# A change to a kernel

A Trainium2 kernel in raw Bass. Each change is traced through the code before it is run; then its result is given, and at the end why.

## The inputs

The reference program's inputs, by name, type and shape:

~~~text
x: float32 [6250, 256]
src: int32 [206250]
dst: int32 [206250]
L0_gnn_W: float32 [256, 64]
L0_gnn_Wl: float32 [4, 64]
L0_gnn_Wr: float32 [4, 64]
L0_gnn_b: float32 [64]
L0_mix_t: float32 [4]
L0_mix_w_qkv: float32 [256, 384]
L0_mix_mem_kv: float32 [2, 4, 32, 4]
L0_mix_w_out: float32 [128, 256]
L0_mix_b_out: float32 [256]
L0_mix_g_out: float32 [256]
L0_mix_g_pre: float32 [256]
L0_ffn_router_w: float32 [8, 256]
L0_ffn_w1: float32 [8, 256, 256]
L0_ffn_b1: float32 [8, 256]
L0_ffn_w2: float32 [8, 256, 256]
L0_ffn_b2: float32 [8, 256]
~~~

## The kernel

This version passes the check below. Parts that the changes do not touch are left out, as marked.

~~~python
import concourse.bass as bass
from concourse import mybir
from contextlib import ExitStack
ALU = mybir.AluOpType
ACT = mybir.ActivationFunctionType
AX = mybir.AxisListType
F32 = mybir.dt.float32
I32 = mybir.dt.int32
U32 = mybir.dt.uint32
P = 128
LN_EPS = 1e-5
TINY = 1e-12
ROW_BITS = 7
NODE_BITS = 13
PAD_NODE = (1 << NODE_BITS) - 1
KEY_BASE = 0x20000000
def make_plan(levels):
    plan = []
    for k in range(1, ROW_BITS + 1):
        plan += [("plain", "A", k, j) for j in range(k - 1, -1, -1)]
    for k in range(ROW_BITS + 1, levels + 1):
        plan.append(("enter", "B", k, k - 1))
        plan += [("plain", "B", k, j) for j in range(k - 2, ROW_BITS - 1, -1)]
        plan.append(("enter", "A", k, ROW_BITS - 1))
        plan += [("plain", "A", k, j) for j in range(ROW_BITS - 2, -1, -1)]
    return plan
def inner(x, w, part):
    v = x[:, part[0]:part[1], :].rearrange("p t (g b l) -> p (t g) b l", b=2, l=w)
    return v[:, :, 0, :], v[:, :, 1, :]
def directed(x, w, a, d, part):
    v = x[:, part[0]:part[1], :].rearrange("p t (g d a b l) -> p (t g) d a b l", d=2, a=a, b=2, l=w)
    return v[:, :, d, :, 0, :], v[:, :, d, :, 1, :]
def outer(x, u, nb):
    n = nb // (2 * u) * (2 * u)
    pairs = []
    if n:
        v = x[:, 0:n, :].rearrange("p (q b u) m -> p q b (u m)", b=2, u=u)
        pairs.append((v[:, :, 0, :], v[:, :, 1, :]))
    left = nb - n - u
    if left > 0:
        pairs.append((x[:, n:n + left, :], x[:, n + u:nb, :]))
        return pairs, (n + left, n + u)
    return pairs, (n, nb)
# ... lines 44 to 58 left out
        def pick(x, d):
            v = x[:, 0:12, :].rearrange("p (q d b) m -> p q d b m", d=2, b=2)
            return v[:, :, d, 0, :], v[:, :, d, 1, :]
# ... lines 62 to 68 left out
def run(eng, n, unroll, head, body):
    end = head + (n - head) // unroll * unroll
    for i in range(head):
        body(i, i % unroll)
    if end > head:
        with eng.Fori(0, (end - head) // unroll) as turn:
            for u in range(unroll):
                body(turn * unroll + (head + u), (head + u) % unroll)
    for i in range(end, n):
        body(i, i % unroll)
def after(eng, sem, i, lag, per=1):
    if isinstance(i, int) and i < lag:
        return
    eng.wait_ge(sem, (i - lag + 1) * per)
def bcast(ap, axis, n):
    v = ap.unsqueeze(axis)
    shape = list(v.shape)
    shape[axis] = n
    return v.broadcast_to(shape)
def gps_layer(nc, x, src, dst, W, Wl, Wr, gnn_b, w_qkv, mem_kv, w_out, b_out, g_out, g_pre,
              router_w, w1, b1, w2, b2, out):
    N, D = x.shape
    E = src.shape[0]
    HD, C = Wl.shape
    _, MH, MD, MEM = mem_kv.shape
    HID = MH * MD
    NE, _, F = w1.shape
    T = -(-N // P)
    TAIL = N - (T - 1) * P
    SCALE = float(MD) ** -0.5
    KC = D // P
    TS = 7
    NS = T // TS
    HALFT = TS * P // 2
    assert T == TS * NS and HID == P and D == HD * C and F == D
    BLK = P * P
    NB = -(-E // BLK)
    LEVELS = (NB * BLK - 1).bit_length()
    assert NB == 13 and LEVELS == 18 and N <= PAD_NODE
    FULL = (NB - 1) * BLK
    ROWS = (E - FULL) // P
    REST = E - FULL - ROWS * P
    HALVES = ((0, 8), (8, NB))
    GT = 2
    GE = GT * P
    RING = 8
    HOTS = 8
    NG = (E + T * (GE - 1)) // GE
    GW = C + HD
    RW = D + HD
    GC = -(-NG // P)
    assert RING % HOTS == 0 and NB * BLK - E >= GE
    plan = make_plan(LEVELS)
    enters = [(n, s) for n, s in enumerate(plan) if s[0] == "enter"]
    table_d = nc.dram_tensor("gather_table", (T * P, GW), F32).ap()
    sorted_d = nc.dram_tensor("sorted_edges", (NB * BLK * 2,), F32).ap()
    groups_d = nc.dram_tensor("group_table", (2, P * GC), I32).ap()
    bases_d = nc.dram_tensor("group_bases", (P * GC,), F32).ap()
    with ExitStack() as ctx:
        def sb(name, shape, dt=F32):
            return ctx.enter_context(nc.sbuf_tensor(name, shape, dt))
        def sem(name):
            return ctx.enter_context(nc.semaphore(name))
        ps = ctx.enter_context(nc.psum_tensor("ps", [P, 8, 512], F32))
        ident = sb("ident", [P, P])
        ones = sb("ones", [P, P])
        lane = sb("lane", [P, P])
        lane_i = sb("lane_i", [P, P], I32)
        row_i = sb("row_i", [P, 1], I32)
# ... lines 138 to 145 left out
        tmpT = sb("tmpT", [P, T])
        el_all = sb("el_all", [P, T, HD + 1])
        big = sb("big", [P, T * RW])
        kv = big[:, 0:T * 2 * HID].rearrange("p (t c) -> p t c", t=T)
        att = big[:, 0:T * D].rearrange("p (t c) -> p t c", t=T)
        acc = big[:, :].rearrange("p (t c) -> p t c", t=T)
        n_sort = NB * P
        A_Q, A_TB = 0, T * HID
        A_E = A_TB + T * GW
        A_K = A_E + 2 * n_sort
        A_END1 = A_K + 3 * n_sort
        A_W1, A_W2 = 0, NE * KC * F
        A_Y = A_W2 + NE * KC * D
        A_H = A_Y + 2 * KC * TS * P
        A_X = A_H + 2 * KC * TS * P
        A_END2 = A_X + 2 * TS * D
        A_G = A_K
# ... lines 163 to 176 left out
        spare = arena[:, A_END1:A_END2]
        stats = spare[:, 0:T * 6].rearrange("p (t s) -> p t s", t=T)
        wT = spare[0:C, T * 6:T * 6 + KC * P].rearrange("p (k n) -> p k n", k=KC)
        b1_r = spare[0:NE * KC, T * 6 + KC * P:T * 6 + (KC + 1) * P]
        gpre_r = spare[0:KC, T * 6 + (KC + 1) * P:T * 6 + (KC + 2) * P]
        junk = spare[:, 0:NB * P // 2].bitcast(mybir.dt.bfloat16).rearrange("p (t l) -> p t l", t=NB)
        bases = spare[:, 0:P * GC]
        assert P * GC <= A_END2 - A_END1 and A_G + GT * (RING * GW + (HOTS + 2) * P + 2 * RW) <= A_END1
        wcat = sb("wcat", [P, KC, GW + HD + 3 * HID])
        CQ = GW + HD
        wlr = sb("wlr", [2 * HD, C])
        wlrT = sb("wlrT", [C, 2 * HD])
        gpre_t = sb("gpre_t", [P, KC])
        wout_s = sb("wout_s", [P, D])
        rows_b = sb("rows_b", [P, 2, D])
        gnnb_t = sb("gnnb_t", [P, C])
        mk_t = sb("mk_t", [P, 2, MEM])
        rw_s = sb("rw_s", [NE, D])
        rwT = sb("rwT", [P, KC, NE])
        b1_t = sb("b1_t", [P, NE, KC])
        b2_s = sb("b2_s", [NE, D])
        xn = [sb(f"xn{i}", [P, D]) for i in range(2)]
        xnT = [sb(f"xnT{i}", [P, KC, P]) for i in range(2)]
        kmx = sb("kmx", [P, 4])
        kmaxp = sb("kmaxp", [P, P])
        kdiag, kmaxb = xn[1][:, 0:P], xn[1][:, P:2 * P]
        mexp = sb("mexp", [P, MEM])
        memT = sb("memT", [MEM, 2, P])
        ctxm = sb("ctxm", [P, P])
        mixw = sb("mixw", [P, D])
        qst = sb("qst", [P, 2, T * MH])
        qT = xnT[0][:, 0, :], xnT[1][:, 0, :]
        sq = xn[0]
        ss = sb("ss", [P, T])
        cnt = sb("cnt", [P, T])
        starts = sb("starts", [P, T + 1])
        gtab = sb("gtab", [P, 4, T])
        gsel = spare[:, 0:GC * T].rearrange("p (g t) -> p g t", g=GC)
        gidx = sb("gidx", [P, GC])
        gsum = sb("gsum", [P, 4, GC])
        gout = sb("gout", [P, 2, GC], I32)
        nthr = sb("nthr", [P, T])
        DLAG, PLAG = 5, 1
        trow = sb("trow", [3, P * GC + RING], I32)
        kd = [sb(f"kd{i}", [P, GT, 2]) for i in range(RING)]
        def ring(start, n, width):
            return [arena[:, start + i * GT * width:start + (i + 1) * GT * width].rearrange("p (c w) -> p c w", c=GT) for i in range(n)]
        gat = ring(A_G, RING, GW)
        hot = ring(A_G + RING * GT * GW, HOTS, P)
        hotT = ring(A_G + RING * GT * GW + HOTS * GT * P, 2, P)
        wx = ring(A_G + RING * GT * GW + (HOTS + 2) * GT * P, 2, RW)
        loc = [sb(f"loc{i}", [P, GT]) for i in range(2)]
        zed = [sb(f"zed{i}", [P, 3, GT * HD]) for i in range(2)]
        den = sb("den", [P, 2, TS * HD])
        st2 = sb("st2", [P, TS, 6])
        mv2 = sb("mv2", [P, TS, 2])
        ln2 = sb("ln2", [P, 3, TS])
        rt = sb("rt", [P, 6, TS * NE])
        top = sb("top", [P, TS, 8])
        topi = sb("topi", [P, TS, 8], U32)
        topf = sb("topf", [P, TS, 8])
        rs = sb("rs", [P, 4, TS])
        comb = [sb(f"comb{i}", [P, TS, NE]) for i in range(2)]
        combT = arena[0:NE, A_X:A_X + TS * P].rearrange("p (t n) -> p t n", t=TS)
        turned = ps[:, 0:4, :].rearrange("p a (b m) -> p (a b) m", m=P)[:, 0:NB, :]
        s_const = sem("s_const")
        s_pad = sem("s_pad")
        s_w = sem("s_w")
        s_xl = sem("s_xl")
        s_edges = sem("s_edges")
        s_step = sem("s_step")
        s_once = sem("s_once")
        s_aonce = sem("s_aonce")
        s_xn = sem("s_xn")
        s_xTp = sem("s_xTp")
        s_xT = sem("s_xT")
        s_proj = sem("s_proj")
        s_kv = sem("s_kv")
        s_base = sem("s_base")
        s_tab = sem("s_tab")
        s_ksub = sem("s_ksub")
        s_kexp = sem("s_kexp")
        s_qTp = sem("s_qTp")
        s_qT = sem("s_qT")
        s_mixp = sem("s_mixp")
        s_soft = sem("s_soft")
        s_scaled = sem("s_scaled")
        s_arow = sem("s_arow")
        s_key = sem("s_key")
        s_cnt = sem("s_cnt")
        s_turned = sem("s_turned")
        s_right = sem("s_right")
        s_gtd = sem("s_gtd")
        s_row = sem("s_row")
        s_srt = sem("s_srt")
        s_zero = sem("s_zero")
        s_first = sem("s_first")
        s_kd = [sem(f"s_kd{i}") for i in range(RING)]
        s_gat = [sem(f"s_gat{i}") for i in range(RING)]
        s_loc = sem("s_loc")
        s_hot = sem("s_hot")
        s_hTp = sem("s_hTp")
        s_hT = sem("s_hT")
        s_el = sem("s_el")
        s_z = sem("s_z")
        s_e = sem("s_e")
        s_wx = sem("s_wx")
        s_agg = sem("s_agg")
        s_acc = sem("s_acc")
        s_ew = sem("s_ew")
        s_pd = sem("s_pd")
        s_pa = sem("s_pa")
        s_pp = sem("s_pp")
        s_yin = sem("s_yin")
        s_carry = sem("s_carry")
        s_carry_pool = sem("s_carry_pool")
        s_carry_sp = sem("s_carry_sp")
        s_h = sem("s_h")
        s_g = sem("s_g")
        s_y = sem("s_y")
        s_moe = sem("s_moe")
        s_out = [sem("s_out0"), sem("s_out1")]
        block = ctx.enter_context(nc.Block())
        at = {}
        def sl(i, n=1):
            return slice(i, i + n) if isinstance(i, int) else bass.ds(i, n)
        NW = 16
        FIRST = 1
        assert RING * GE <= FIRST * BLK
        EARLY = 30
        LATE = [(EARLY, 39), (39, T)]
        COUNTS = [0, 0, 13, 8, 12, 16]
        assert sum(COUNTS) == T
        CTX = [(0, 21), (21, T)]
        ROWS_AT = 6
        CHUNKS = [(0, 11), (11, 24), (24, 38), (38, T)]
        assert (LEVELS - ROW_BITS) == ROWS_AT + len(CHUNKS) + 1
        PD = ["den", "rden", "avg", "bias", "neg", "elu", "x2", "stats", "mv", "rstd", "nmr", "lmax", "lsub", "lsum",
              "lrec", "prob", "top", "topi", "topf", "psum", "pmax", "prec", "w", "eq1", "c1", "eq2", "c2", "comb"] + [f"b2{u}" for u in range(4)]
        PA = ["eexp", "sd", "y"] + [f"yT{t}" for t in range(TS)] + ["lexp", "cTa", "cTb"]
        PP = [f"yTp{t}" for t in range(TS)] + ["logits", "cTpa", "cTpb"] + [f"b2p{u}" for u in range(4)]
        def count(names, st, name):
            return st * len(names) + names.index(name) + 1
        UNITS = [(0, 2), (2, 4), (4, 6), (6, 7)]
        NU = len(UNITS)
        def gathered(g, u):
            return (g - u) * (16 * GT // RING) + 16 * GT
        def loaded(g, u):
            return (g - u) * (16 // RING) + 16
        def blocks_of(eng, row, g):
            return nc.values_load_multi_w_load_instructions(
                trow[row:row + 1, sl(g, RING)], engines=[eng.engine], min_val=0, max_val=T - 1,
                skip_runtime_bounds_check_because="DVE clamps the block to T - 1 where it works the table out, and the rest of the row is zero")[1]
        @block.vector
        def _(dve):
            n = [0]
            def step(ins, name=None):
                ins.then_inc(s_step, 1)
                n[0] += 1
                if name:
                    at[name] = n[0]
                dve.wait_ge(s_step, n[0])
            dve.wait_ge(s_const, 4)
            step(dve.memset(eps_t[:, :], LN_EPS))
            step(dve.memset(ctxm[:, :], 0.0))
            step(dve.tensor_copy(lane[:, :], lane_i[:, :]))
            step(dve.tensor_scalar(nthr[:, :], lane[:, 0:T], -float(P), 0.5, ALU.mult, ALU.add))
            step(dve.tensor_reduce(sign7[:, :], ident[:, :].rearrange("p (a b) -> p a b", b=2)[:, :, 1], AX.X, ALU.add))
            step(dve.tensor_scalar(sign7[:, :], sign7[:, :], 2.0, -1.0, ALU.mult, ALU.add))
            step(dve.memset(el_all[:, :, HD:HD + 1], 1e30), "const")
            dve.wait_ge(s_once, 1)
            small = ps[:, 4, :]
            dve.tensor_copy(wT[:, :, :], small[0:C, 0:KC * P].rearrange("p (k n) -> p k n", k=KC))
            dve.tensor_copy(wlrT[:, :], small[0:C, KC * P:KC * P + 2 * HD])
            o = KC * P + 2 * HD
            dve.tensor_copy(rwT[:, :, :], small[:, o:o + KC * NE].rearrange("p (k e) -> p k e", k=KC))
            o += KC * NE
# ... lines 354 to 358 left out
            dve.wait_ge(s_once, 2)
            step(dve.tensor_copy(wcat[:, :, C:CQ], ps[:, 5, 0:KC * 2 * HD].rearrange("p (k h) -> p k h", k=KC)), "wcat")
            dve.wait_ge(s_xl, 16 * 5)
            for t in range(T):
# ... lines 363 to 377 left out
            def attention(level, place):
# ... lines 379 to 415 left out
                if piece == (6, 2):
# ... lines 417 to 423 left out
                    step(dve.tensor_copy(rowf[:, :], row_i[:, :]))
                    step(dve.tensor_scalar(gidx[:, :], lane[:, 0:GC], rowf[:, 0:1], None, ALU.add))
                    before = gsel[:, :, :]
                    step(dve.tensor_tensor(before, bcast(gtab[:, 2, :], 1, GC), bcast(gidx[:, :], 2, T), ALU.is_le))
                    step(dve.tensor_reduce(gsum[:, 0, :], before, AX.X, ALU.add))
                    step(dve.tensor_tensor(before, before, bcast(gtab[:, 1, :], 1, GC), ALU.mult))
                    step(dve.tensor_reduce(gsum[:, 1, :], before, AX.X, ALU.add))
                    step(dve.tensor_tensor(before, bcast(gtab[:, 2, :], 1, GC), bcast(gidx[:, :], 2, T), ALU.is_le))
                    step(dve.tensor_tensor(before, before, bcast(gtab[:, 0, :], 1, GC), ALU.mult))
                    step(dve.tensor_reduce(gsum[:, 2, :], before, AX.X, ALU.add))
                    step(dve.tensor_tensor(gidx[:, :], gidx[:, :], gsum[:, 1, :], ALU.subtract))
# ... lines 435 to 449 left out
            m, cur, done, entries = 1, 0, [1, 1], 0
            for kind, side, k, j in plan:
                a, b = keys[cur], keys[1 - cur]
                if (k, j) == (ROW_BITS, ROW_BITS - 1):
                    dve.wait_ge(s_key, m)
                    dve.tensor_scalar(b, a, sign7[:, 0:1], None, ALU.mult).then_inc(s_key, 1)
                    m += 1
                    done, cur = [m, m], 1 - cur
                    a, b = b, a
                if kind == "plain" and j >= 2 * ROW_BITS:
                    dve.wait_ge(s_key, m)
                    reads, lone = outer(a, 1 << (j - 2 * ROW_BITS), NB)
                    for (al, ah), (bl, bh) in zip(reads, outer(b, 1 << (j - 2 * ROW_BITS), NB)[0]):
                        dve.tensor_tensor(bl, al, ah, ALU.min).then_inc(s_key, 1)
                        dve.tensor_tensor(bh, al, ah, ALU.max).then_inc(s_key, 1)
                        m += 2
                    dve.tensor_copy(b[:, lone[0]:lone[1], :], a[:, lone[0]:lone[1], :]).then_inc(s_key, 1)
                    m += 1
                    done = [m, m]
                elif kind == "plain":
                    w = 1 << (j if side == "A" else j - ROW_BITS)
                    for h, part in enumerate(HALVES):
                        dve.wait_ge(s_key, done[h])
                        if side == "A" and k < ROW_BITS:
                            views = [(directed(a, w, 1 << (k - 1 - j), d, part), directed(b, w, 1 << (k - 1 - j), d, part), d) for d in range(2)]
                        else:
                            views = [(inner(a, w, part), inner(b, w, part), 1)]
                        for (al, ah), (bl, bh), up in views:
                            dve.tensor_tensor(bl, al, ah, ALU.min if up else ALU.max).then_inc(s_key, 1)
                            dve.tensor_tensor(bh, al, ah, ALU.max if up else ALU.min).then_inc(s_key, 1)
                            m += 2
                        done[h] = m
                else:
                    parts = ((0, NB),) if side == "B" and k > 2 * ROW_BITS else HALVES
                    for h, part in enumerate(parts):
                        entries += 1
                        dve.wait_ge(s_right, entries)
                        pairs, lone = enter_pairs(k, part, NB) if side == "B" else ([(lambda v: inner(v, P // 2, part), 0)], None)
                        for pick, sign in pairs:
                            left, rite, (bl, bh) = pick(turned)[0], pick(right)[1], pick(b)
                            for o_, op in ((bl, ALU.min), (bh, ALU.max)):
                                if sign == 0:
                                    dve.tensor_tensor(o_, left, rite, op).then_inc(s_key, 1)
                                else:
                                    x0, x1 = (left, rite) if sign > 0 else (rite, left)
                                    dve.scalar_tensor_tensor(out=o_, in0=x0, scalar=-1.0, in1=x1, op0=ALU.mult, op1=op).then_inc(s_key, 1)
                                m += 1
                        if lone:
                            dve.tensor_scalar(b[:, lone[0]:lone[1], :], turned[:, lone[0]:lone[1], :], float(lone[2]), None, ALU.mult).then_inc(s_key, 1)
                            m += 1
                        done[h] = m
                    if len(parts) == 1:
                        done = [m, m]
                cur = 1 - cur
                if side == "A" and k > ROW_BITS:
                    attention(k - ROW_BITS - 1, ROW_BITS - 1 - j)
                at[(kind, side, k, j)] = (list(done), cur)
            dve.wait_ge(s_key, m)
            dve.wait_ge(s_cnt, T)
            for name, r in (("pair0", slice(0, FIRST)), ("pair", slice(FIRST, NB))):
                res, tmp = keys[cur][:, r, :], keys[1 - cur][:, r, :]
                step(dve.tensor_scalar(tmp.bitcast(I32), res.bitcast(I32), NODE_BITS, PAD_NODE, ALU.logical_shift_right, ALU.bitwise_and))
                step(dve.tensor_scalar(pair[:, r, :, 1].bitcast(I32), res.bitcast(I32), PAD_NODE, None, ALU.bitwise_and))
                step(dve.tensor_copy(pair[:, r, :, 0], tmp.bitcast(I32)), name)
            dve.wait_ge(s_row, 64)
            home = [None]
            def logit(g, u, part):
                par = u % 2
                zz = [zed[par][:, k_, :].rearrange("p (c h) -> p c h", c=GT) for k_ in range(3)]
                pz = ps[:, 2 + par, 0:GT * (HD + 1)].rearrange("p (c h) -> p c h", c=GT)
                if part == 0:
                    dve.wait_ge(s_el, g + 1)
                    dve.wait_ge(s_gat[u], gathered(g, u))
                    dve.tensor_tensor(zz[0], pz[:, :, 0:HD], gat[u][:, :, C:GW], ALU.add).then_inc(s_z, 1)
                if part == 1:
                    dve.wait_ge(s_z, g * 3 + 1)
                    dve.scalar_tensor_tensor(out=zz[1], in0=zz[0], scalar=0.2, in1=zz[0], op0=ALU.mult, op1=ALU.max).then_inc(s_z, 1)
                if part == 2:
                    dve.wait_ge(s_z, g * 3 + 2)
                    dve.tensor_tensor(zz[2], pz[:, :, HD:HD + 1].broadcast_to([P, GT, HD]), zz[1], ALU.min).then_inc(s_z, 1)
            def one_hot(g, u):
                dve.wait_ge(s_loc, g + 1)
                after(dve, s_agg, g, HOTS)
                dve.tensor_tensor(hot[u % HOTS][:, :, :], bcast(lane[:, :], 1, GT), bcast(loc[u % 2][:, :], 2, P), ALU.is_equal).then_inc(s_hot, 1)
            def weigh(g, u):
                par = u % 2
                dve.wait_ge(s_e, g + 1)
                e4 = bcast(wx[par][:, :, D:RW], 3, C)
                x4 = bcast(gat[u][:, :, 0:C], 2, HD)
                dve.tensor_tensor(wx[par][:, :, 0:D].rearrange("p c (h d) -> p c h d", h=HD), x4, e4, ALU.mult).then_inc(s_wx, 1)
            def add_up(g, par, b):
                dve.wait_ge(s_agg, g + 1)
                if isinstance(g, int) and g == 0:
                    dve.wait_ge(s_zero, 2)
                after(dve, s_acc, g, 1)
                dve.tensor_tensor(acc[:, bass.ds(b, 1), :], ps[:, 4 + par:5 + par, 0:RW], acc[:, bass.ds(b, 1), :], ALU.add).then_inc(s_acc, 1)
            def group(g, u):
                now = g if isinstance(g, int) else NG // 2
                thinks = 2 <= now < NG + 2
                if u == 0:
                    home[0] = blocks_of(dve, 1, g)
                if thinks:
                    logit(g - 2, (u - 2) % RING, 0)
                if now < NG:
                    one_hot(g, u)
                if thinks:
                    logit(g - 2, (u - 2) % RING, 1)
                if 5 <= now < NG + 5:
                    add_up(g - 5, (u - 5) % 2, home[0][u])
                if thinks:
                    logit(g - 2, (u - 2) % RING, 2)
                if 3 <= now < NG + 3:
                    weigh(g - 3, (u - 3) % RING)
            run(dve, NG, RING, RING, group)
            for g in range(NG, NG + 5):
                group(g, g % RING)
            dve.wait_ge(s_acc, NG)
            def did(ins, st, name, plain=False):
                ins.then_inc(s_pd, 1)
                dve.wait_ge(s_pd, count(PD, st, name))
                if plain:
                    dve.sem_inc(s_carry, 1)
            def prepare(st, par, e):
                accs = acc[:, sl(st * TS, TS), :]
                rows = base[:, sl(st * TS, TS), :]
                m4 = mid.rearrange("p t (h d) -> p t h d", h=HD)
                dn = [den[:, k_, :].rearrange("p (t h) -> p t h", t=TS) for k_ in range(2)]
                r = [rt[:, k_, :].rearrange("p (t e) -> p t e", t=TS) for k_ in range(6)]
                lg = ps[:, 6, 0:TS * NE].rearrange("p (t e) -> p t e", t=TS)
                if e == 0:
                    did(dve.tensor_scalar(dn[0], accs[:, :, D:RW], TINY, None, ALU.max), st, "den")
                    did(dve.reciprocal(dn[1], dn[0]), st, "rden")
                    after(dve, s_yin, st, 1)
                    did(dve.tensor_tensor(m4, accs[:, :, 0:D].rearrange("p t (h d) -> p t h d", h=HD), bcast(dn[1], 3, C), ALU.mult), st, "avg")
                if e == 1:
                    m3 = mid.rearrange("p t (h d) -> p (t h) d", h=HD)
                    did(dve.tensor_tensor(m3, m3, bcast(gnnb_t[:, :], 1, TS * HD), ALU.add), st, "bias")
                    did(dve.tensor_scalar(low, mid, 0.0, None, ALU.min), st, "neg")
                    dve.wait_ge(s_pa, count(PA, st, "eexp"))
                    did(dve.scalar_tensor_tensor(out=mid, in0=mid, scalar=0.0, in1=low, op0=ALU.max, op1=ALU.add), st, "elu")
                    did(dve.scalar_tensor_tensor(out=rows, in0=mid, scalar=-1.0, in1=rows, op0=ALU.add, op1=ALU.add), st, "x2")
                if e == 2:
                    for t in range(TS):
                        ins = dve.bn_stats(st2[:, t, :], base[:, sl(st * TS + t), :])
                    did(ins, st, "stats", True)
                    for t in range(TS):
                        ins = dve.bn_aggr(mv2[:, t, :], st2[:, t, :])
                    did(ins, st, "mv")
                    dve.wait_ge(s_pa, count(PA, st, "sd"))
                    did(dve.reciprocal(ln2[:, 1, :], ln2[:, 0, :]), st, "rstd")
                    did(dve.scalar_tensor_tensor(out=ln2[:, 2, :], in0=mv2[:, :, 0], scalar=-1.0, in1=ln2[:, 1, :], op0=ALU.mult, op1=ALU.mult), st, "nmr")
                if e == 5:
                    dve.wait_ge(s_pp, count(PP, st, "logits"))
                    did(dve.tensor_reduce(rs[:, 0, :], lg, AX.X, ALU.max), st, "lmax")
                    did(dve.tensor_tensor(r[0], lg, bcast(rs[:, 0, :], 2, NE), ALU.subtract), st, "lsub")
                if e == 6:
                    dve.wait_ge(s_pa, count(PA, st, "lexp"))
                    did(dve.tensor_reduce(rs[:, 1, :], r[1], AX.X, ALU.add), st, "lsum")
                    did(dve.reciprocal(rs[:, 2, :], rs[:, 1, :]), st, "lrec")
                    did(dve.tensor_tensor(r[2], r[1], bcast(rs[:, 2, :], 2, NE), ALU.mult), st, "prob", True)
                    for t in range(TS):
                        ins = dve.max(top[:, t, :], r[2][:, t, :])
# ... lines 612 to 618 left out
                    did(dve.reciprocal(rs[:, 0, :], rs[:, 3, :]), st, "prec")
                    did(dve.tensor_tensor(top[:, :, 2:4], top[:, :, 0:2], bcast(rs[:, 0, :], 2, 2), ALU.mult), st, "w")
                    for c, (q0, q1) in enumerate((("eq1", "c1"), ("eq2", "c2"))):
                        did(dve.tensor_tensor(r[3 + c], bcast(lane[:, 0:NE], 1, TS), topf[:, :, c:c + 1].broadcast_to([P, TS, NE]), ALU.is_equal), st, q0)
                        did(dve.tensor_tensor(r[3 + c], r[3 + c], top[:, :, 2 + c:3 + c].broadcast_to([P, TS, NE]), ALU.mult), st, q1)
                    did(dve.tensor_tensor(comb[par][:, :, :], r[3], r[4], ALU.add), st, "comb")
# ... lines 625 to 631 left out
            def gather_in(st, par, e, u):
                unit = (st * NE + e) * NU + u
                dve.wait_ge(s_y, unit + 1)
                if not (isinstance(unit, int) and unit < NU):
                    dve.wait_ge(s_moe, unit - NU + 1)
                t0, t1 = UNITS[u]
                for t in range(t0, t1):
                    tok = base[:, sl(st * TS + t), :]
                    ins = dve.scalar_tensor_tensor(out=tok, in0=ps[:, 4 + u % 2:5 + u % 2, (t - t0) * D:(t - t0 + 1) * D],
                                                   scalar=comb[par][:, t, e:e + 1], in1=tok, op0=ALU.mult, op1=ALU.add)
                ins.then_inc(s_moe, 1)
            def supertile(st, par, last=False):
                for e in range(NE):
                    if not last:
                        prepare(st + 1, 1 - par, e)
                    for u in range(NU):
                        gather_in(st, par, e, u)
# ... lines 649 to 653 left out
        def _(pe):
# ... lines 655 to 659 left out
            o = KC * P
            pe.transpose(small[0:C, o:o + 2 * HD], wlr[:, :], ident[0:2 * HD, 0:2 * HD])
            o += 2 * HD
            for k in range(KC):
                pe.transpose(small[:, o:o + NE], rw_s[:, k * P:k * P + P], ident[0:NE, 0:NE])
# ... lines 665 to 669 left out
            for k in range(KC):
                ins = pe.matmul(ps[:, 5, k * 2 * HD:(k + 1) * 2 * HD], wT[:, k, :], wlrT[:, :], start=True, stop=True)
            ins.then_inc(s_once, 1)
            pe.wait_ge(s_step, at["wcat"])
            def turn_x(i, u):
                pe.wait_ge(s_xn, i + 1)
                after(pe, s_xT, i, 2)
                for k in range(KC):
                    ins = pe.transpose(ps[:, 4 + u, k * P:k * P + P], xn[u][:, k * P:k * P + P], ident[:, :])
                ins.then_inc(s_xTp, 1)
            def project(i, u):
                pe.wait_ge(s_xT, i + 1)
                after(pe, s_kv, i, 2)
                for k in range(KC):
                    ins = pe.matmul(ps[:, 6 + u, 0:CQ + 3 * HID], xnT[u][:, k, :], wcat[:, k, :], start=(k == 0), stop=(k == KC - 1))
                ins.then_inc(s_proj, 1)
            def tile(i, u):
                turn_x(i, u)
                if not (isinstance(i, int) and i == 0):
                    project(i - 1, 1 - u)
            run(pe, EARLY, 2, 4, tile)
            def turn_q(t):
                if t >= 2:
                    pe.wait_ge(s_qT, t - 1)
                pe.transpose(ps[:, 6 + t % 2, 0:P], q_all[:, t, :], ident[:, :]).then_inc(s_qTp, 1)
            def mix(t):
                pe.wait_ge(s_qT, t + 1)
                if t >= 2:
                    pe.wait_ge(s_arow, t - 1)
                pe.matmul(ps[:, 4 + t % 2, 0:D], qT[t % 2], mixw[:, :], start=True, stop=False)
                pe.matmul(ps[:, 4 + t % 2, 0:D], ones[0:1, :], rows_b[0:1, 0, :], start=False, stop=True).then_inc(s_mixp, 1)
# ... lines 701 to 751 left out
            def turn_hot(g, u):
                par = u % 2
                pe.wait_ge(s_hot, g + 1)
                after(pe, s_hT, g, 2)
                for c in range(GT):
                    ins = pe.transpose(ps[:, par, c * P:c * P + P], hot[u % HOTS][:, c, :], ident[:, :])
                ins.then_inc(s_hTp, 1)
            def aggregate(g, u):
                par = u % 2
                pe.wait_ge(s_wx, g + 1)
                after(pe, s_acc, g, 2)
                for c in range(GT):
                    ins = pe.matmul(ps[:, 4 + par, 0:RW], hot[u % HOTS][:, c, :], wx[par][:, c, :], start=(c == 0), stop=(c == GT - 1))
                ins.then_inc(s_agg, 1)
            home = [None]
            def spread_el(g, u, b):
                par = u % 2
                pe.wait_ge(s_hT, g + 1)
                after(pe, s_z, g, 2, 3)
                for c in range(GT):
                    ins = pe.matmul(ps[:, 2 + par, c * (HD + 1):(c + 1) * (HD + 1)], hotT[par][:, c, :],
                                    el_all[:, bass.ds(b, 1), :].rearrange("p a h -> p (a h)"), start=True, stop=True)
                ins.then_inc(s_el, 1)
            def group(g, u):
                now = g if isinstance(g, int) else NG // 2
                if u == 0:
                    home[0] = blocks_of(pe, 2, g)
                if 4 <= now < NG + 4:
                    aggregate(g - 4, (u - 4) % RING)
                if 1 <= now < NG + 1:
                    spread_el(g - 1, (u - 1) % RING, home[0][u])
                if now < NG:
                    turn_hot(g, u)
# ... lines 785 to 787 left out
            def prepare(st, par, e):
                if e == 4:
                    pe.wait_ge(s_pa, count(PA, st, "y"))
                    after(pe, s_pd, st, 1, len(PD))
                    for t in range(TS):
                        if t >= 2:
# ... lines 794 to 819 left out
            def hidden(st, par, e):
                for f in range(KC):
                    for c in range(2):
                        bank = (st * NE + e) * 4 + f * 2 + c
                        after(pe, s_g, bank, 4)
                        for k in range(KC):
                            ins = pe.matmul(ps[:, f * 2 + c, 0:HALFT], w1_s[:, e, k, f * P:f * P + P],
                                            yT[par][:, k, c * HALFT:(c + 1) * HALFT], start=(k == 0), stop=(k == KC - 1))
                        ins.then_inc(s_h, 1)
            def outward(st, par, e):
                pe.wait_ge(s_g, (st * NE + e) * 4 + 4)
                for u, (t0, t1) in enumerate(UNITS):
                    unit = (st * NE + e) * NU + u
                    after(pe, s_moe, unit, 2)
                    for t in range(t0, t1):
                        for k in range(KC):
                            ins = pe.matmul(ps[:, 4 + u % 2, (t - t0) * D:(t - t0 + 1) * D], hT[e % 2][:, k, t * P:t * P + P],
                                            w2_s[:, e, k, :], start=(k == 0), stop=(k == KC - 1))
                    ins.then_inc(s_y, 1)
            def supertile(st, par, last=False):
                for e in range(NE):
                    if not last:
                        prepare(st + 1, 1 - par, e)
                    if e < NE - 1:
                        hidden(st, par, e + 1)
                    elif not last:
                        hidden(st + 1, 1 - par, 0)
                    outward(st, par, e)
# ... lines 848 to 856 left out
        def _(act):
# ... lines 858 to 862 left out
            def normalise(i, u):
                after(act, s_xTp, i, 2)
                after(act, s_base, i, 2)
                act.activation(xn[u][:, :], base[:, i, :] if isinstance(i, int) else base[:, sl(i), :].rearrange("p a c -> p (a c)"),
                               ACT.Identity, bias=nmr[:, sl(i)], scale=rstd[:, sl(i)]).then_inc(s_xn, 1)
            def copy_xT(i, u):
                act.wait_ge(s_xTp, i + 1)
                after(act, s_proj, i, 2)
                act.activation(xnT[u][:, :, :], ps[:, 4 + u, 0:D].rearrange("p (k n) -> p k n", k=KC), ACT.Copy).then_inc(s_xT, 1)
            def store(i, u):
                act.wait_ge(s_proj, i + 1)
                proj = ps[:, 6 + u:7 + u, :]
                act.activation(tb[:, sl(i), :], proj[:, :, 0:GW], ACT.Copy)
                act.activation(el_all[:, sl(i), 0:HD], proj[:, :, GW:CQ], ACT.Copy)
                act.activation(q_all[:, sl(i), :], proj[:, :, CQ:CQ + HID], ACT.Copy, scale=rsc[:, sl(i)])
                act.activation(kv[:, sl(i), :], proj[:, :, CQ + HID:CQ + 3 * HID], ACT.Copy, scale=rsc[:, sl(i)]).then_inc(s_kv, 1)
            def tile(i, u):
                now = i if isinstance(i, int) else T // 2
                if now < T:
                    normalise(i, u)
                if 1 <= now < T + 1:
                    copy_xT(i - 1, 1 - u)
                if 2 <= now:
                    store(i - 2, u)
            run(act, EARLY, 2, 2, tile)
            def count_sources(blocks):
                for b in blocks:
                    if b:
                        act.wait_ge(s_cnt, b)
                    act.activation(junk, src_i, ACT.Sign, bias=nthr[:, b:b + 1], accum_out=cnt[:, b:b + 1]).then_inc(s_cnt, 1)
            def copy_qT(t):
                act.wait_ge(s_qTp, t + 1)
                if t >= 2:
                    act.wait_ge(s_mixp, t - 1)
                act.activation(qT[t % 2], ps[:, 6 + t % 2, 0:P], ACT.Copy).then_inc(s_qT, 1)
            def row(t):
                act.wait_ge(s_mixp, t + 1)
                act.activation(att[:, t, :], ps[:, 4 + t % 2, 0:D], ACT.Copy)
                if t:
                    act.wait_ge(s_arow, t)
                act.activation(sq[:, :], ps[:, 4 + t % 2, 0:D], ACT.Square, accum_out=ss[:, t:t + 1]).then_inc(s_arow, 1)
            def attention(piece):
                if piece < len(LATE):
                    t0, t1 = LATE[piece]
                    for t in range(t0, t1 + 2 * (t1 == T)):
                        tile(t, t % 2)
                if piece == 2:
                    act.wait_ge(s_step, at["nkmx"])
                    act.activation(mexp[:, :], mk_t[:, 0, :], ACT.Exp, bias=kmx[:, 2:3]).then_inc(s_aonce, 1)
                if piece == 3:
                    for c in range(NS):
                        act.wait_ge(s_ksub, c + 1)
                        kc = kv[:, TS * c:TS * c + TS, 0:HID]
                        act.activation(kc, kc, ACT.Exp).then_inc(s_kexp, 1)
                if piece == 4:
                    act.wait_ge(s_soft, 1)
                    act.activation(q_all[:, :, :], q_all[:, :, :], ACT.Exp).then_inc(s_aonce, 1)
                if 0 <= piece - ROWS_AT < len(CHUNKS):
                    t0, t1 = CHUNKS[piece - ROWS_AT]
                    for t in range(t0, t1):
                        copy_qT(t)
                        if t > t0:
                            row(t - 1)
                    row(t1 - 1)
                    act.wait_ge(s_arow, t1)
                    act.activation(ss[:, t0:t1], ss[:, t0:t1], ACT.Sqrt, scale=1.0 / D).then_inc(s_aonce, 1)
            act.wait_ge(s_edges, 96)
            turns = 0
            counted = 0
            for i, (_, side, k, j) in enters:
                parts = ((0, NB),) if side == "B" and k > 2 * ROW_BITS else HALVES
                for part in parts:
                    turns += 2 // len(parts)
                    act.wait_ge(s_turned, turns)
                    pairs = enter_pairs(k, part, NB)[0] if side == "B" else [(lambda v: inner(v, P // 2, part), 0)]
                    for pick, _ in pairs:
                        ins = act.activation(pick(right)[1], pick(turned)[1], ACT.Copy)
                    ins.then_inc(s_right, 1)
                if side == "A":
                    level = k - ROW_BITS - 1
                    attention(level)
                    if level < len(COUNTS):
                        count_sources(range(counted, counted + COUNTS[level]))
                        counted += COUNTS[level]
            kept = CHUNKS[-1][0] * D
            for n_, (c0, c1) in enumerate(((0, kept), (kept, T * RW))):
                act.wait_ge(s_scaled, 3 * (len(CHUNKS) - 1 + n_))
                act.activation(big[:, c0:c1], ones[:, 0:1].broadcast_to([P, c1 - c0]), ACT.Copy, scale=0.0).then_inc(s_zero, 1)
            def load_expert(e):
                if e == 0:
                    act.wait_ge(s_tab, 16)
                    act.wait_ge(s_qTp, T)
                act.dma_start(w1_s[:, e, :, :], w1[e].rearrange("(k p) f -> p k f", p=P)).then_inc(s_ew, 16)
                act.dma_start(w2_s[:, e, :, :], w2[e].rearrange("(k p) f -> p k f", p=P)).then_inc(s_ew, 16)
            def weights(g, u):
                par = u % 2
                act.wait_ge(s_z, g * 3 + 3)
                after(act, s_agg, g, 2)
                act.activation(wx[par][:, :, D:RW], zed[par][:, 2, :].rearrange("p (c h) -> p c h", c=GT), ACT.Exp).then_inc(s_e, 1)
            def copy_hot(g, u):
                par = u % 2
                act.wait_ge(s_hTp, g + 1)
                after(act, s_el, g, 2)
                act.activation(hotT[par][:, :, :], ps[:, par, 0:GT * P].rearrange("p (c n) -> p c n", c=GT), ACT.Copy).then_inc(s_hT, 1)
            def locate(g, u):
                act.wait_ge(s_kd[u], loaded(g, u))
                after(act, s_hot, g, 2)
                act.activation(loc[u % 2][:, :], kd[u][:, :, 0], ACT.Identity, bias=bases[:, sl(g)]).then_inc(s_loc, 1)
            def group(g, u):
                now = g if isinstance(g, int) else NG // 2
                if now < NG:
                    locate(g, u)
                if 1 <= now < NG + 1:
                    copy_hot(g - 1, (u - 1) % RING)
                if 3 <= now < NG + 3:
                    weights(g - 3, (u - 3) % RING)
                if isinstance(g, int) and g < NE:
                    load_expert(g)
            assert NE <= RING
            act.wait_ge(s_row, 64)
            run(act, NG, RING, RING, group)
            for g in range(NG, NG + 3):
                group(g, g % RING)
            def did(ins):
                ins.then_inc(s_pa, 1)
            def prepare(st, par, e):
                if e == 1:
                    act.wait_ge(s_pd, count(PD, st, "neg"))
                    did(act.activation(low, low, ACT.Exp))
                if e == 2:
                    act.wait_ge(s_pd, count(PD, st, "mv"))
                    did(act.activation(ln2[:, 0, :], mv2[:, :, 1], ACT.Sqrt, bias=eps_t[:, 0:1]))
                if e == 3:
                    act.wait_ge(s_pd, count(PD, st, "nmr"))
                    for t in range(TS):
                        ins = act.activation(mid[:, t:t + 1, :], base[:, sl(st * TS + t), :], ACT.Identity, bias=ln2[:, 2, t:t + 1], scale=ln2[:, 1, t:t + 1])
                    did(ins)
                if e == 4:
                    for t in range(TS):
                        act.wait_ge(s_pp, count(PP, st, f"yTp{t}"))
                        did(act.activation(yT[par][:, :, t * P:t * P + P], ps[:, 6 + t % 2, 0:D].rearrange("p (k n) -> p k n", k=KC), ACT.Copy))
                if e == 5:
                    act.wait_ge(s_pd, count(PD, st, "lsub"))
                    did(act.activation(rt[:, 1, :], rt[:, 0, :], ACT.Exp))
                if e == 7:
                    act.wait_ge(s_pp, count(PP, st, "cTpa"))
                    did(act.activation(combT[:, 0:4, :], ps[0:NE, 7, :].rearrange("p (t n) -> p t n", t=4), ACT.Copy))
                    act.wait_ge(s_pp, count(PP, st, "cTpb"))
                    did(act.activation(combT[:, 4:TS, :], ps[0:NE, 6, 0:(TS - 4) * P].rearrange("p (t n) -> p t n", t=TS - 4), ACT.Copy))
            def gelus(st, par, e):
                last_unit = (st * NE + e - 1) * NU
                if not (isinstance(last_unit, int) and last_unit <= 0):
                    act.wait_ge(s_y, last_unit)
                for f in range(KC):
                    for c in range(2):
                        act.wait_ge(s_h, (st * NE + e) * 4 + f * 2 + c + 1)
                        act.activation(hT[e % 2][:, f, c * HALFT:(c + 1) * HALFT], ps[:, f * 2 + c, 0:HALFT], ACT.Gelu,
                                       bias=b1_t[:, e, f:f + 1]).then_inc(s_g, 1)
            def supertile(st, par, last=False):
                for e in range(NE):
                    if not last:
                        prepare(st + 1, 1 - par, e)
                    if e < NE - 1:
                        gelus(st, par, e + 1)
                    elif not last:
                        gelus(st + 1, 1 - par, 0)
# ... lines 1029 to 1036 left out
        def _(pool):
# ... lines 1038 to 1048 left out
            def add_x(i, u):
                pool.wait_ge(s_xn, i + 1)
                b = base[:, sl(i), :]
                pool.tensor_tensor(b, b, xn[u][:, :].unsqueeze(1), ALU.add).then_inc(s_base, 1)
            run(pool, T, 2, 2, add_x)
            pool.wait_ge(s_step, at["kmaxb"])
            for c in range(NS):
                kc = kv[:, TS * c:TS * c + TS, 0:HID]
                pool.tensor_tensor(kc, kc, bcast(kmaxb[:, :], 1, TS), ALU.subtract).then_inc(s_ksub, 1)
            q4 = q_all[:, :, :].rearrange("p t (h d) -> p (t h) d", h=MH)
            pool.wait_ge(s_step, at["qmax"])
            pool.tensor_tensor(q4, q4, bcast(qst[:, 0, :], 2, MD), ALU.subtract).then_inc(s_soft, 1)
            pool.wait_ge(s_step, at["qrec"])
            pool.tensor_tensor(q4, q4, bcast(qst[:, 1, :], 2, MD), ALU.mult).then_inc(s_soft, 1)
            for c, (t0, t1) in enumerate(CHUNKS):
                pool.wait_ge(s_step, at[f"scale{c}"])
                rows, n_ = att[:, t0:t1, :], t1 - t0
                pool.tensor_tensor(rows, rows, bcast(tmpT[:, t0:t1], 2, D), ALU.mult).then_inc(s_scaled, 1)
                pool.wait_ge(s_scaled, 3 * c + 1)
                pool.tensor_tensor(rows, rows, bcast(rows_b[:, 1, :], 1, n_), ALU.mult).then_inc(s_scaled, 1)
                pool.wait_ge(s_scaled, 3 * c + 2)
                pool.tensor_tensor(base[:, t0:t1, :], base[:, t0:t1, :], rows, ALU.add).then_inc(s_scaled, 1)
            pool.wait_ge(s_tab, 16)
            pool.wait_ge(s_step, at["pair"])
            def gather(g, u):
                pool.wait_ge(s_kd[u], loaded(g, u))
                after(pool, s_wx, g, RING)
                pool.sem_inc(s_carry_pool, 1)
                for c in range(GT):
                    pool.indirect_dma_start(gat[u][:, c, :], None, table_d,
                                            bass.IndirectOffsetOnAxis(ap=kd[u][:, c, 1:2].bitcast(I32), axis=0)).then_inc(s_gat[u], 16)
            run(pool, NG, RING, RING, gather)
            def seed(st, par):
                pool.wait_ge(s_pa, count(PA, st, "y"))
                tok = base[:, sl(st * TS, TS), :]
                pool.tensor_tensor(tok, tok, mid, ALU.add).then_inc(s_yin, 1)
            run(pool, NS, 2, 2, seed)
        @block.sync
        def _(sp):
            loads = [(wcat[:, k, 0:C], W[k * P:k * P + P, :]) for k in range(KC)]
            loads += [(wcat[:, k, CQ:], w_qkv[k * P:k * P + P, :]) for k in range(KC)]
            loads += [(wlr[0:HD, :], Wr), (wlr[HD:2 * HD, :], Wl), (rw_s[:, :], router_w), (wout_s[:, :], w_out), (b2_s[:, :], b2)]
            loads += [(b1_r[:, :], b1.rearrange("e (k p) -> (e k) p", p=P)), (gpre_r[:, :], g_pre.rearrange("(k p) -> k p", p=P))]
            loads += [(mk_t[:, a, :], mem_kv[a].rearrange("h d m -> (h d) m")) for a in range(2)]
# ... lines 1093 to 1121 left out
            def load_group(g, u):
# ... lines 1123 to 1127 left out
                if not (isinstance(g, int) and g < RING):
                    sp.wait_ge(s_loc, g - RING + 1)
                    sp.wait_ge(s_gat[u], gathered(g, u) - 16 * GT)
                    sp.sem_inc(s_carry_sp, 1)
                first = sp.value_load(trow[0:1, sl(g)], min_val=0, max_val=E * 2)
# ... lines 1133 to 1135 left out
            def store(st, par):
                sp.wait_ge(s_moe, (st + 1) * (NE * NU))
                rows = out[0:(T - 1) * P, :].rearrange("(t p) c -> p t c", p=P)
                if isinstance(st, int) and st == NS - 1:
                    sp.dma_start(rows[:, TS * st:T - 1, :], base[:, TS * st:T - 1, :]).then_inc(s_out[par], 16)
                    sp.dma_start(out[(T - 1) * P:N, :], base[0:TAIL, T - 1, :]).then_inc(s_out[par], 16)
                else:
                    sp.dma_start(rows[:, sl(st * TS, TS), :], base[:, sl(st * TS, TS), :]).then_inc(s_out[par], 16)
# ... lines 1144 to 1147 left out
_INS = ["x", "src", "dst", "L0_gnn_W", "L0_gnn_Wl", "L0_gnn_Wr", "L0_gnn_b", "L0_mix_w_qkv", "L0_mix_mem_kv", "L0_mix_w_out",
        "L0_mix_b_out", "L0_mix_g_out", "L0_mix_g_pre", "L0_ffn_router_w", "L0_ffn_w1", "L0_ffn_b1", "L0_ffn_w2", "L0_ffn_b2"]
_OUTS = [((6250, 256), "float32")]
def kernel(**inputs):
# ... lines 1152 to 1157 left out
    for name in _INS:
        a = _np.ascontiguousarray(inputs[name])
        arrays[f"in_{name}_dram"] = a
        args.append(nc.dram_tensor(f"in_{name}_dram", a.shape, _mybir.dt.from_np(a.dtype), kind="ExternalInput").ap())
    for i, (shape, dtype) in enumerate(_OUTS):
        dt = _mybir.dt.from_np(_np.dtype(dtype))
        args.append(nc.dram_tensor(f"out_{i}_dram", shape, dt, kind="ExternalOutput").ap())
# ... lines 1165 to 1168 left out
~~~

## The check

Each version is built for the chip and then run in the instruction-level simulator with its race detector on. The run must end, and the outputs must be finite and agree with the reference within bounds. A version can fail by a data race, a semaphore race, a deadlock, NaN or inf, wrong values, a read of memory that it has not written, or a refusal by the build. The simulator fills memory that was never written with NaN and refuses most reads of bytes that still belong to an earlier tile.

## Change 1, to the kernel above

~~~diff
--- before.py
+++ after.py
@@ -239,7 +239,10 @@
         comb = [sb(f"comb{i}", [P, TS, NE]) for i in range(2)]
         combT = arena[0:NE, A_X:A_X + TS * P].rearrange("p (t n) -> p t n", t=TS)
         turned = ps[:, 0:4, :].rearrange("p a (b m) -> p (a b) m", m=P)[:, 0:NB, :]
+        plane = ps[:, 6, 0:P]
+        pw = [ps[:, 7, i * GT * HD:(i + 1) * GT * HD].rearrange("p (c h) -> p c h", c=GT) for i in range(2)]
         s_const = sem("s_const")
+        s_plane = sem("s_plane")
         s_pad = sem("s_pad")
         s_w = sem("s_w")
         s_xl = sem("s_xl")
@@ -512,6 +515,9 @@
                 step(dve.tensor_scalar(pair[:, r, :, 1].bitcast(I32), res.bitcast(I32), PAD_NODE, None, ALU.bitwise_and))
                 step(dve.tensor_copy(pair[:, r, :, 0], tmp.bitcast(I32)), name)
             dve.wait_ge(s_row, 64)
+            dve.wait_ge(s_qT, T)
+            dve.tensor_copy(plane, lane[:, :]).then_inc(s_plane, 1)
+            dve.wait_ge(s_plane, 1)
             home = [None]
             def logit(g, u, part):
                 par = u % 2
@@ -530,11 +536,11 @@
             def one_hot(g, u):
                 dve.wait_ge(s_loc, g + 1)
                 after(dve, s_agg, g, HOTS)
-                dve.tensor_tensor(hot[u % HOTS][:, :, :], bcast(lane[:, :], 1, GT), bcast(loc[u % 2][:, :], 2, P), ALU.is_equal).then_inc(s_hot, 1)
+                dve.tensor_tensor(hot[u % HOTS][:, :, :], bcast(plane, 1, GT), bcast(loc[u % 2][:, :], 2, P), ALU.is_equal).then_inc(s_hot, 1)
             def weigh(g, u):
                 par = u % 2
                 dve.wait_ge(s_e, g + 1)
-                e4 = bcast(wx[par][:, :, D:RW], 3, C)
+                e4 = bcast(pw[par], 3, C)
                 x4 = bcast(gat[u][:, :, 0:C], 2, HD)
                 dve.tensor_tensor(wx[par][:, :, 0:D].rearrange("p c (h d) -> p c h d", h=HD), x4, e4, ALU.mult).then_inc(s_wx, 1)
             def add_up(g, par, b):
@@ -958,7 +964,9 @@
                 par = u % 2
                 act.wait_ge(s_z, g * 3 + 3)
                 after(act, s_agg, g, 2)
-                act.activation(wx[par][:, :, D:RW], zed[par][:, 2, :].rearrange("p (c h) -> p c h", c=GT), ACT.Exp).then_inc(s_e, 1)
+                z_in = zed[par][:, 2, :].rearrange("p (c h) -> p c h", c=GT)
+                act.activation(pw[par], z_in, ACT.Exp)
+                act.activation(wx[par][:, :, D:RW], z_in, ACT.Exp).then_inc(s_e, 1)
             def copy_hot(g, u):
                 par = u % 2
                 act.wait_ge(s_hTp, g + 1)
~~~

### Trace

**Step 1. The diff by hunk.**
- Hunk 1 adds `plane = ps[:, 6, 0:P]` (PSUM bank 6, 512 bytes per partition), `pw`, two slices of `GT * HD` columns that are both in bank 7, and the semaphore `s_plane`.
- Hunk 2: after `s_row`, DVE waits `s_qT` at T, copies `lane` to `plane`, raises `s_plane` and waits for 1.
- Hunk 3: `one_hot` reads `plane` in place of `lane`; `weigh` reads `pw[par]` in place of `wx[par][:, :, D:RW]`.
- Hunk 4: ACT's `weights` runs the Exp twice, into `pw[par]` and then into `wx`; only the second raises `s_e`.

**Step 2. Shapes and operand rules.** `plane` is [P, 128] and `bcast(plane, 1, GT)` gives [P, 2, 128], matching `hot`. `pw[par]` is [P, 2, HD], and `bcast(..., 3, C)` gives [P, 2, HD, C], matching `x4`. The output view has the same shape. Everything is fp32, so the PSUM writes are 4-byte. The Trainium skill's PSUM page allows a VectorE instruction one tensor input from PSUM. `one_hot` pairs `plane` with `loc` in SBUF, and `weigh` pairs `pw` with `gat` in SBUF, so each has one. The operands are legal.

**Step 3. Does anyone still use bank 6 when `plane` is written?** PE's `turn_q(t)` writes bank `6 + t % 2`, and ACT's `copy_qT(t)` reads it and raises `s_qT` by 1 per t. The last trip is t = T-1, so `dve.wait_ge(s_qT, T)` stands after every such read. Each transpose came before its read through `s_qTp`. The earlier `project` and `store` use of bank 6 precedes these turns, since PE's pass of `tile` feeds q_all. PE lines 701 to 751 are left out, so any further use of the bank there is not judged. Later, `prepare` on PE transposes into bank 6 only after `pe.wait_ge(s_pa, count(PA, st, "y"))`. That value depends on DVE's prepare, which follows `dve.wait_ge(s_acc, NG)`, and so on every `one_hot`. During the group loop PE uses banks 0 to 5: `par`, `2 + par` and `4 + par`. Bank 6 is DVE's alone there.

**Step 4. Is `plane` visible to `one_hot`?** The copy raises `s_plane`, and the next line waits for it. One increment and one wait on one engine leave no second way to meet the value. This is closed by `dve.wait_ge(s_plane, 1)`.

**Step 5. Does `weigh(g)` see the new `pw[par]`?** `weigh` waits `s_e >= g + 1`, raised by the second activation. The first was issued ahead of it, and ScalarE's queue is strict FIFO per the Trainium skill's PSUM page; `store` rests four activations on its last increment likewise, though FIFO alone speaks of order and not of landing. The suspicion is weak: the second Exp comes after the first on the same engine and goes through the same pipeline. It is not the decisive place.

**Step 6. Is `pw[par]` overwritten while an old reader still has it?** `weights(g)` runs `after(act, s_agg, g, 2)`, which waits `s_agg >= g - 1`. For g = 2 that is 1: `aggregate(0)` done, and it waited `s_wx >= 1`, so `weigh(0)` is done. The same bytes are therefore safe: slot 0 is free before group 2 writes it. For g = 20 the wait is 19, which puts `weigh(18)` behind it.

**Step 7. Both parities share bank 7. Can ACT write one while DVE reads the other?** The neighbouring pair is `weights(g)` writing `pw[g % 2]` and `weigh(g-1)` reading `pw[(g-1) % 2]`, at different columns of bank 7 and on the same 128 partitions. Trip by trip for g = 1:
- DVE `group(3, 3)` runs `logit(1, 1, 0)`, `one_hot(3)`, `logit(1, 1, 1)`, `logit(1, 1, 2)`, and then `weigh(0)`. Part 2 takes `s_z` to 6.
- `weigh(0)` waits only `s_e >= 1`, raised by `weights(0)`.
- ACT `group(4, 4)` runs `locate(4)`, `copy_hot(3)`, then `weights(1)`, which waits `s_z >= 6`; `after(act, s_agg, 1, 2)` returns at once since 1 < 2.

So the third logit increment releases ACT's Exp into bank 7, and the next DVE instruction in order is the read of bank 7.

**Step 8. Does another wait order that pair?** `locate(4)` waits `s_hot >= 3`, and `copy_hot(3)` waits `s_hTp >= 4`, reached once `one_hot(3)` is done, plus `s_el >= 2`. In DVE's group 3, `one_hot(3)` stands before `weigh(0)`, so neither wait covers `weigh(0)`. In the other direction `weigh(0)` never waits for `s_e >= 2`. The pair is open both ways.

In the middle, g = 20: ACT needs `s_z >= 63` and `s_agg >= 19`. The latter covers `weigh(18)` only; `weigh(19)` follows part 2 of `logit(20)` on DVE, so it is open again. In the last trip, g = NG-1, `weights(NG-1)` against `weigh(NG-2)` has the same form.

**Step 9. Does distance in columns save it?** The Trainium skill's PSUM page says two different engines on one bank and quadrant at once raise a collision, disjoint columns included, with reads mostly returning wrong data and colliding writes sometimes dropped. The old buffers avoid this: `ps[:, par]`, `ps[:, 2 + par]` and `ps[:, 4 + par]` give each parity its own bank, whereas `pw` does not. `wx` before the change was in SBUF, where disjoint slots carry no such rule.

**Step 10. Bank 7 at its ends.** The last odd `turn_q` result is read by ACT itself in `copy_qT`, before its own first `weights`. PE's later writes to bank 7 in prepare come after `s_acc` at NG. Nothing further is found there.

**Step 11. Weighing.** No deadlock appears: the added waits are on `s_qT`, which ACT raises T times before its group loop, and on DVE's own `s_plane`. The unordered ACT write and DVE read of bank 7 recur for nearly every group, starting with `weights(1)` beside `weigh(0)`. Wrong values would only follow from that. The forecast is a race report of the PSUM bank kind.

Verdict before the run: it fails with a data race (chance of passing: 9 in 100).

### Result

The version failed with a data race.

~~~text
PsumBankConflict: PSUM bank conflict (core 0): Activation WRITE(ps) and the earlier DVE READ(ps) both use PSUM bank 7, partitions 0-31, and nothing orders them: the earlier instruction is DVE instruction #989 and engine Activation is only synchronized with DVE instructions through #988.
Prior Instruction I-1502 : DVE TensorTensor wait:S[s_e]>=1 out=[dt.float32@arena_set+16580:[[18944, 128], [260, 2], [1, 256]]] in=[dt.float32@arena_set+12932:[[18944, 128], [68, 2], [0, 4], [1, 64]], dt.float32@ps_set+3584:[[4096, 128], [1, 8], [0, 64]]] op=AluOpType.mult  update:S[s_wx]++1
Current Instruction I-8139 : ACT Activation wait:S[s_z]>=6 out=[dt.float32@ps_set+3592:[[4096, 128], [1, 8]]] in=[dt.float32@zed1_set+16:[[24, 128], [1, 8]], 0, 1, 0] func=ActivationFunctionType.Exp 
~~~

## Trying a fix

Steps 7 to 9 found this fault. The message names DVE #989, `weigh(0)`, reading `pw[0]` at offset 3584, against ACT's `weights(1)` writing `pw[1]` at 3592, both in bank 7. ACT's `S[s_z]>=6` reaches only #988. ACT must also wait for the preceding group's `s_wx`; banks 0 to 5 serve PE and bank 6 holds `plane`.

~~~diff
--- before.py
+++ after.py
@@ -965,4 +965,5 @@
                 act.wait_ge(s_z, g * 3 + 3)
                 after(act, s_agg, g, 2)
+                after(act, s_wx, g, 1)
                 z_in = zed[par][:, 2, :].rearrange("p (c h) -> p c h", c=GT)
                 act.activation(pw[par], z_in, ACT.Exp)
~~~

`weights(g)` now waits for `s_wx` at g, so `weigh(g-1)` has left bank 7; `weigh(g)` still waits for `s_e` at g + 1. The next `s_wx` increment thus follows the wait. No cycle appears: `weigh(g-1)` ends DVE's group g + 2 and needs only ACT work ahead of `weights(g)`. What remains is a fault hidden behind the first, perhaps in left-out lines or the unsignalled first Exp, a small risk. Chance of passing: 88 in 100.

The patched version passed the check.

The run confirms that `after(act, s_wx, g, 1)` cures the fault in the simulator; the patched version was not run on a chip. Both moves into PSUM stay. Given up is the overlap of `weights(g)`, its SBUF Exp included, with `weigh(g-1)`. The forecast's "needs only ACT work ahead" is too narrow: `add_up` and `logit` stand ahead of `weigh(g-1)` on DVE and wait for PE through `s_agg` and `s_el`.

## Why change 1 failed

The PSUM page cited in step 9 gives the deciding rule: accesses of two different engines to one bank and quadrant must be ordered, whatever the columns. Before the change `weigh` read `wx[par][:, :, D:RW]`, in SBUF, with a slot per parity.

A run on a chip could go wrong if the accesses overlap (not run): the page measures a collision error and mostly wrong reads for ScalarE with VectorE, even at disjoint columns.

The trace in hindsight. Steps 7 and 8 decided it and hold.

Step 9 is loose in "colliding writes sometimes dropped": the PSUM page says a colliding ScalarE or VectorE write is mostly dropped, while one colliding only with a read landed intact. Here the damage would fall on DVE's read.

Step 5 rests on a guess, "goes through the same pipeline". The patched version keeps that arrangement with one `s_e` increment and passes the simulator; the chip was not run. Step 3 leaves PE's unseen lines unjudged, and step 10 speaks of PE's partly left-out `prepare`.

To carry over. When a double-buffered value moves from SBUF to PSUM, check whether its slots share a bank and quadrant. If they do, look for waits that keep every access of one engine apart from every access of the other, reads and writes alike, even where the two touch different slots.
